# Start of the expert phase: full first gather issued earlier, expert 0's low weight parts split between VectorE and GPSIMD, and the second expert's list work moved later

A Trainium2 kernel in raw Bass, reviewed for correctness before it was run.

## The reference

~~~python
import numpy as np
import jax
import jax.numpy as jnp
def _softmax(x, axis=-1):
    return jax.nn.softmax(x, axis=axis)
def _gelu(x):
    return jax.nn.gelu(x, approximate=True)
def _silu(x):
    return jax.nn.silu(x)
def _sigmoid(x):
    return jax.nn.sigmoid(x)
def _layernorm(x, axis=-1, eps=1e-05):
    m = jnp.mean(x, axis=axis, keepdims=True)
    v = jnp.var(x, axis=axis, keepdims=True)
    return (x - m) / jnp.sqrt(v + eps)
def _scatter_add(tgt, idx, src, axis=0):
    return tgt.at[idx].add(src)
def _segment_sum(src, seg, n):
    return jax.ops.segment_sum(src, seg, n)
kernel_name = 'mk_seq_preln_d1_jaxref_r4_4f9719'
def setup_inputs(seed: int=0):
    np.random.seed(seed)
    _w = jnp.asarray
    def _L0_attn_setup():
        import jax, jax.numpy as jnp
        import numpy as np
        D_MODEL = 256
        N_HEADS = 16
        D_HEAD = D_MODEL // N_HEADS
        WINDOW = 64
        DILATION = 1
        GLOBAL_IDX = (0,)
        NEG_INF = float('-inf')
        def longformer_mask(seq_len):
            i = jnp.arange(seq_len)[:, None]
            j = jnp.arange(seq_len)[None, :]
            d = jnp.abs(i - j)
            window_ok = (d <= WINDOW) & (d % DILATION == 0)
            is_global = jnp.zeros((seq_len,), dtype=bool).at[jnp.array(GLOBAL_IDX)].set(True)
            global_ok = is_global[:, None] | is_global[None, :]
            return jnp.where(window_ok | global_ok, 0.0, NEG_INF).astype(jnp.float32)
        key = jax.random.key(seed)
        ks = jax.random.split(key, 9)
        s = 1.0 / np.sqrt(D_MODEL)
        inp = {'x': jax.random.normal(ks[0], (2, 512, D_MODEL), dtype=jnp.float32)}
        for n, kw, kb in (('q', ks[1], ks[2]), ('k', ks[3], ks[4]), ('v', ks[5], ks[6]), ('o', ks[7], ks[8])):
            inp['W' + n] = jax.random.uniform(kw, (D_MODEL, D_MODEL), jnp.float32, -s, s)
            inp['b' + n] = jax.random.uniform(kb, (D_MODEL,), jnp.float32, -s, s)
        return inp
    _L0_attn_in = _L0_attn_setup()
    def _L0_ffn_setup():
        import jax, jax.numpy as jnp
        import numpy as np
        E = 16
        F_C = 2.0
        D = 256
        I = 4 * D
        IS = 2 * D
        B, S = (4, 256)
        key = jax.random.key(seed)
        ks = jax.random.split(key, 8)
        w = 0.02
        return {'hidden_states': jax.random.normal(ks[0], (B, S, D), dtype=jnp.float32), 'gate_w': jax.random.normal(ks[1], (E, D), dtype=jnp.float32) * w, 'Wg': jax.random.normal(ks[2], (E, I, D), dtype=jnp.float32) * w, 'Wu': jax.random.normal(ks[3], (E, I, D), dtype=jnp.float32) * w, 'Wd': jax.random.normal(ks[4], (E, D, I), dtype=jnp.float32) * w, 'Sg': jax.random.normal(ks[5], (IS, D), dtype=jnp.float32) * w, 'Su': jax.random.normal(ks[6], (IS, D), dtype=jnp.float32) * w, 'Sd': jax.random.normal(ks[7], (D, IS), dtype=jnp.float32) * w}
    _L0_ffn_in = _L0_ffn_setup()
    _d = {'L0_attn_x': _L0_attn_in['x'], 'L0_attn_Wq': _L0_attn_in['Wq'], 'L0_attn_bq': _L0_attn_in['bq'], 'L0_attn_Wk': _L0_attn_in['Wk'], 'L0_attn_bk': _L0_attn_in['bk'], 'L0_attn_Wv': _L0_attn_in['Wv'], 'L0_attn_bv': _L0_attn_in['bv'], 'L0_attn_Wo': _L0_attn_in['Wo'], 'L0_attn_bo': _L0_attn_in['bo'], 'L0_ffn_gate_w': _L0_ffn_in['gate_w'], 'L0_ffn_Wg': _L0_ffn_in['Wg'], 'L0_ffn_Wu': _L0_ffn_in['Wu'], 'L0_ffn_Wd': _L0_ffn_in['Wd'], 'L0_ffn_Sg': _L0_ffn_in['Sg'], 'L0_ffn_Su': _L0_ffn_in['Su'], 'L0_ffn_Sd': _L0_ffn_in['Sd']}
    _x0 = _d['L0_attn_x']
    _d['L0_attn_x'] = jax.random.normal(jax.random.fold_in(jax.random.key(seed), 1), (8, 512, 256), dtype=_x0.dtype)
    del _x0
    return _d
def reference(L0_attn_x, L0_attn_Wq, L0_attn_bq, L0_attn_Wk, L0_attn_bk, L0_attn_Wv, L0_attn_bv, L0_attn_Wo, L0_attn_bo, L0_ffn_gate_w, L0_ffn_Wg, L0_ffn_Wu, L0_ffn_Wd, L0_ffn_Sg, L0_ffn_Su, L0_ffn_Sd):
    def _L0_attn_ref(x, Wq, bq, Wk, bk, Wv, bv, Wo, bo):
        import jax, jax.numpy as jnp
        import numpy as np
        D_MODEL = 256
        N_HEADS = 16
        D_HEAD = D_MODEL // N_HEADS
        WINDOW = 64
        DILATION = 1
        GLOBAL_IDX = (0,)
        NEG_INF = float('-inf')
        def longformer_mask(seq_len):
            i = jnp.arange(seq_len)[:, None]
            j = jnp.arange(seq_len)[None, :]
            d = jnp.abs(i - j)
            window_ok = (d <= WINDOW) & (d % DILATION == 0)
            is_global = jnp.zeros((seq_len,), dtype=bool).at[jnp.array(GLOBAL_IDX)].set(True)
            global_ok = is_global[:, None] | is_global[None, :]
            return jnp.where(window_ok | global_ok, 0.0, NEG_INF).astype(jnp.float32)
        B, S, _ = x.shape
        scale = D_HEAD ** (-0.5)
        def split_heads(t):
            return t.reshape(B, S, N_HEADS, D_HEAD).transpose(0, 2, 1, 3)
        Q = split_heads(x @ Wq + bq)
        K = split_heads(x @ Wk + bk)
        V = split_heads(x @ Wv + bv)
        scores = jnp.einsum('bhqd,bhkd->bhqk', Q, K) * scale
        scores = scores + longformer_mask(S)[None, None]
        attn = jax.nn.softmax(scores, axis=-1)
        out = jnp.einsum('bhqk,bhkd->bhqd', attn, V)
        out = out.transpose(0, 2, 1, 3).reshape(B, S, D_MODEL)
        return out @ Wo + bo
    def _L0_ffn_ref(hidden_states, gate_w, Wg, Wu, Wd, Sg, Su, Sd):
        import jax, jax.numpy as jnp
        import numpy as np
        E = 16
        F_C = 2.0
        D = 256
        I = 4 * D
        IS = 2 * D
        B, S = (4, 256)
        b, s, d = hidden_states.shape
        T = b * s
        C = int(T * F_C / E)
        flat_x = hidden_states.reshape(T, d)
        logits = flat_x @ gate_w.T
        scores = jax.nn.softmax(logits, axis=-1).T
        topk_weight, topk_idx = jax.lax.top_k(scores, C)
        xg = flat_x[topk_idx]
        g = jnp.einsum('ecd,eid->eci', xg, Wg)
        u = jnp.einsum('ecd,eid->eci', xg, Wu)
        h = jax.nn.gelu(g, approximate=False) * u
        eo = jnp.einsum('eci,edi->ecd', h, Wd)
        eo = eo * topk_weight[..., None]
        flat_out = jnp.zeros_like(flat_x).at[topk_idx.reshape(-1)].add(eo.reshape(-1, d))
        out = flat_out.reshape(b, s, d)
        sg = hidden_states @ Sg.T
        su = hidden_states @ Su.T
        shared = jax.nn.gelu(sg, approximate=False) * su @ Sd.T
        return out + shared
    x = L0_attn_x
    x = x + _L0_attn_ref(_layernorm(x, axis=-1), L0_attn_Wq, L0_attn_bq, L0_attn_Wk, L0_attn_bk, L0_attn_Wv, L0_attn_bv, L0_attn_Wo, L0_attn_bo)
    x = x + _L0_ffn_ref(_layernorm(x, axis=-1), L0_ffn_gate_w, L0_ffn_Wg, L0_ffn_Wu, L0_ffn_Wd, L0_ffn_Sg, L0_ffn_Su, L0_ffn_Sd)
    return x
_drawn_inputs = setup_inputs
def setup_inputs(seed=0):
    import zlib
    import numpy as np
    out = dict(_drawn_inputs(seed))
    spreads = {}
    factors = {'L0_attn_Wq': 4.519,
     'L0_attn_bq': 8.0,
     'L0_attn_Wk': 4.494,
     'L0_attn_bk': 64.0,
     'L0_ffn_gate_w': 8.0,
     'L0_ffn_Wg': 8.0,
     'L0_ffn_Wu': 8.0,
     'L0_ffn_Wd': 8.0,
     'L0_ffn_Sg': 8.0,
     'L0_ffn_Su': 8.0,
     'L0_ffn_Sd': 8.0}
    for name, (base, spread) in spreads.items():
        noise = np.random.default_rng([zlib.crc32(name.encode()), seed]).standard_normal(out[name].shape)
        drawn = base * np.exp(spread * noise) if base else spread * noise
        out[name] = jnp.asarray(drawn.astype(out[name].dtype))
    for name, factor in factors.items():
        out[name] = (out[name] * factor).astype(out[name].dtype)
    return out
~~~

## The kernel before

This version passed the check below.

Parts that the change does not touch are left out, as marked.

~~~python
from contextlib import ExitStack
import numpy as np
import concourse.bass as bass
from concourse import mybir
F32 = mybir.dt.float32
F32R = mybir.dt.float32r
BF16 = mybir.dt.bfloat16
I32 = mybir.dt.int32
U32 = mybir.dt.uint32
ALU = mybir.AluOpType
ACT = mybir.ActivationFunctionType
AX = mybir.AxisListType.X
P = 128
B, S, D = 8, 512, 256
T = B * S
NH, DH = 16, 16
WIN = 64
KD = D // P
NT = S // P
E, I, IS = 16, 1024, 512
CAP = T * 2 // E
BITS = 30
PER = BITS // (B - 2)
CT = CAP // P
KI, KS_ = I // P, IS // P
EPS = 1e-5
SCALE = DH ** -0.5
NEG = -1e30
HQ = 4
UB = NH // HQ
NU = B * UB
VW = 32
M_ROW = 96
RING = 3
SL = 5
ZC = P + 1
ZS = NT * ZC
LO = [0] + [P * i - WIN for i in range(1, NT)]
HI = [S] + [min(P * i + P + WIN, S) for i in range(1, NT)]
W = [h - l for l, h in zip(LO, HI)]
WZ = [w + 2 for w in W]
SIDE = ZC + 1
FAR = [0, WIN + SIDE, WIN, WIN]
UPPER = [0, SIDE, SIDE, ZC]
def three(h_l, h_r, l_l, l_r):
    return ((h_l, h_r), (h_l, l_r), (l_l, h_r))
def is_peeled(step, n):
    return isinstance(step, int) and step < n
def wait_alone(eng, tally, sem, value):
    eng.wait_ge(sem, value)
    eng.sem_inc(tally[eng.engine], 1)
def build(nc, d):
    with ExitStack() as ctx:
        def sem(name):
            return ctx.enter_context(nc.semaphore(name))
        def scratch(name, shape):
            return nc.dram_tensor(name, shape, F32).ap()
# ... lines 58 to 62 left out
        ident = ctx.enter_context(nc.sbuf_tensor("ident", [P, P], F32))
        bias = ctx.enter_context(nc.sbuf_tensor("bias_qk", [P, 2, KD], F32))
        eps = ctx.enter_context(nc.sbuf_tensor("eps", [P, 1], F32))
# ... lines 66 to 68 left out
        ks = att.enter_context(nc.sbuf_tensor("ks", [P, SL, HQ, ZS], F32R))
        qs = att.enter_context(nc.sbuf_tensor("qs", [P, SL, HQ, ZS], F32R))
        v = att.enter_context(nc.sbuf_tensor("v", [P, B * NT, D], F32))
        mask = att.enter_context(nc.sbuf_tensor("mask16", [P, S + WZ[1]], BF16))
        ident16 = att.enter_context(nc.sbuf_tensor("ident16", [P, P], BF16))
        qk_in = [sem(f"a_qk_in{s}") for s in range(SL)]
        qk = att.enter_context(nc.sbuf_tensor("qk", [P, 2, 4, KD, NT, ZC], F32R))
# ... lines 76 to 80 left out
def mlp(nc, d, sem, tally, ident, eps):
    TT = T // P
    with ExitStack() as ctx:
        def sb(name, shape, dt=F32):
            return ctx.enter_context(nc.sbuf_tensor(name, shape, dt))
# ... lines 86 to 94 left out
        with ExitStack() as early:
            ht_b = early.enter_context(nc.sbuf_tensor("ht_b", [P, 3, 2, KD, S], F32R))
# ... lines 97 to 100 left out
def project(nc, d, sem, tally, ident, bias, eps, ks, qs, vs, mask, ident16, qk_in, qk, out_s):
    with ExitStack() as ctx:
        def sb(name, shape, dt=F32):
            return ctx.enter_context(nc.sbuf_tensor(name, shape, dt))
# ... lines 105 to 117 left out
        ps_t = ctx.enter_context(nc.psum_tensor("ps_t", [P, KD, S], F32))
        ps_qk = ctx.enter_context(nc.psum_tensor("ps_qk", [P, 4, S], F32))
        ps_v = ctx.enter_context(nc.psum_tensor("ps_v", [P, 2, 2, D], F32))
# ... lines 121 to 141 left out
        with nc.Block() as block:
            @block.sync
            def _(sp):
# ... lines 145 to 152 left out
                sp.dma_start(m32[:], d["mask"]).then_inc(m_in, 16)
                def step(i, h, more):
                    b = i * 2 + h
                    if more:
# ... lines 157 to 190 left out
            def _(act):
# ... lines 192 to 209 left out
                hi_parts(0, 0)
                def step(b, h, first, more):
                    if more:
                        std_of(b + 1)
# ... lines 214 to 224 left out
            def _(dve):
                def norm(i, h, b, first):
# ... lines 227 to 229 left out
                    for t in range(NT):
                        wait_alone(dve, tally, stat_s, b * NT + (t + 1))
                        dve.bn_aggr(mv[:, t], stats[:, t]).then_inc(mv_s, 1)
                    dve.wait_ge(std_s, b + 1)
# ... lines 234 to 241 left out
                def lo_parts(b, h):
                    dve.wait_ge(thi_s, b + 1)
                    dve.tensor_tensor(xt_lo[:, h], ps_t[:], xt_hi[:, h].bitcast(F32),
                                      ALU.subtract).then_inc(tlo_s, 1)
                def qk_lo(b, h):
                    for n in range(4):
                        w, m = n // 2, n % 2
                        dve.wait_ge(qhi_s, b * 4 + (n + 1))
                        dve.scalar_tensor_tensor(out=qk[:, h, 2 * w + 1, m, :, 0:P], in0=ps_qk[:, n].rearrange("p (k i) -> p k i", i=P),
                                                 scalar=bias[:, w, m:m + 1], in1=qk[:, h, 2 * w, m, :, 0:P].bitcast(F32),
                                                 op0=ALU.add, op1=ALU.subtract).then_inc(qlo_s, 1)
                def v_out(b):
                    for n in range(2):
# ... lines 255 to 258 left out
                dve.wait_ge(whi, 1)
                dve.tensor_tensor(w_lo[:], w32[:], w_hi[:].bitcast(F32), ALU.subtract).then_inc(wlo, 1)
                lo_parts(0, 0)
                norm(0, 1, 1, True)
# ... lines 263 to 275 left out
            def _(pe):
# ... lines 277 to 312 left out
                pe.wait_ge(wlo, 1)
                def step(b, h, first, more):
                    q_and_k(b, h, first)
                    if more:
# ... lines 317 to 329 left out
def attend(nc, d, sem, tally, ks, qs, vs, mask, ident16, qk_in, qk_out):
    with ExitStack() as ctx:
        def sb(name, shape, dt=F32):
            return ctx.enter_context(nc.sbuf_tensor(name, shape, dt))
# ... lines 334 to 340 left out
        DC = NH * S // P
        den = sb("den", [P, DC])
        ps_s = ctx.enter_context(nc.psum_tensor("ps_s", [P, RING, S], F32))
        ps_p = ctx.enter_context(nc.psum_tensor("ps_p", [P, 2, 2, S], F32))
        ps_o = ctx.enter_context(nc.psum_tensor("ps_o", [P, S], F32))
# ... lines 346 to 362 left out
        SCORES = [(j, h) for j in range(NT) for h in range(HQ)]
        TJOBS = [(i, p) for i in range(NT) for p in range(HQ // 2)]
        SG, SJ = len(SCORES), len(TJOBS)
        N0 = P + WIN
        MK = P // 32
        LOADS, MROWS = 6, MK
# ... lines 369 to 374 left out
        with nc.Block() as block:
# ... lines 376 to 440 left out
            def _(dve):
                def maxima(u):
# ... lines 443 to 450 left out
                    m = mx[:, u % 2].rearrange("p h j -> p (h j)")
                    dve.tensor_scalar(nm[:, 0], m, -1.0, None, ALU.mult).then_inc(neg_s, 1)
                    dve.wait_ge(neg_s, 2 * u + 1)
                    dve.scalar_tensor_tensor(out=nm[:, 1], in0=m, scalar=-1.0, in1=nm[:, 0].bitcast(F32),
                                             op0=ALU.mult, op1=ALU.subtract).then_inc(neg_s, 1)
                    dve.wait_ge(neg_s, 2 * u + 2)
                    if u >= 2:
# ... lines 458 to 584 left out
def front(nc, d, sem, tally, ident, eps, group, wparts, pm, probs, seg_probs, cur, blk, before, lists, weights, ht_b):
    SWC = 2 * KD * IS + KS_ * D
    UG = UB // KD
    HC = 7
    GPS = 3
# ... lines 590 to 592 left out
    DC = NH * S // P
    with ExitStack() as ctx:
        def sb(name, shape, dt=F32):
            return ctx.enter_context(nc.sbuf_tensor(name, shape, dt))
# ... lines 597 to 629 left out
        with ExitStack() as late:
            def sl(name, shape):
                return late.enter_context(nc.sbuf_tensor(name, shape, F32))
# ... lines 633 to 640 left out
        rd = sb("rd", [P, KD, S])
        hn = sb("hn", [P, 2, NT, D])
        ot_hi = sb("ot_hi", [P, KD, S], F32R)
        ot_lo = sb("ot_lo", [P, KD, S], F32R)
        ps_gu = ctx.enter_context(nc.psum_tensor("ps_gu", [P, 2, S], F32))
        ps_y = ctx.enter_context(nc.psum_tensor("ps_y", [P, S], F32))
        ps_t = ctx.enter_context(nc.psum_tensor("ps_t3", [P, KD, S], F32))
        ps_w0 = ctx.enter_context(nc.psum_tensor("ps_w", [P, 2, D], F32))
        ps_n = ctx.enter_context(nc.psum_tensor("ps_n", [P, S], F32))
        ps_c = ctx.enter_context(nc.psum_tensor("ps_c", [P, S], F32))
        ps_w = [ps_w0[:], ps_c[:].rearrange("p (j n) -> p j n", j=2)]
        ps_g = ps_n[:, 64:64 + NT * E].rearrange("p (t e) -> p t e", t=NT)
        LIST = slice(16, 16 + lists.COLS)
# ... lines 654 to 705 left out
        SPLIT, NUMBERED = 3, 10
        def ht(b, part):
            return ht_b[:, b - 3, part] if 3 <= b < 6 else ht_a[:, b % 3, part]
        def up(w, n, k, m):
            o = (n * KD + k) * IS + m * P
            return w[:, o:o + P]
        def down(w, k):
            o = 2 * KD * IS + k * D
            return w[:, o:o + D]
        def y_bank(b, t):
            return ps_t[:, 0, 0:D] if b >= 2 and t % 2 else ps_y[:, 0:D]
        with nc.Block() as block:
            @block.sync
            def _(sp):
# ... lines 720 to 733 left out
                def store_hn(b):
                    sp.wait_ge(hn_s, b + 1)
                    sp.dma_start(d["hn"].rearrange("(b t p) n -> b p t n", t=NT, p=P)[b], hn[:, b % 2]).then_inc(hn_out[b % 2], 16)
                load_ot(0)
                load_rd(0)
# ... lines 739 to 760 left out
                sp.dma_start(bits_f[:], d["bits"]).then_inc(bits_in, 16)
                sp.dma_start(lists.iota32[:], d["iota"]).then_inc(lists.in_s, 16)
                sp.dma_start(lists.ids32[:], d["ids"]).then_inc(lists.in_s, 16)
                def store(b):
                    sp.wait_ge(yev_s, b * NT + NT)
# ... lines 766 to 770 left out
                for n in range(3):
                    weights.load(sp, d, 0, n)
                for b in range(4, B):
                    store(b)
# ... lines 775 to 777 left out
            def _(pool):
                def parts(b):
                    pool.wait_ge(othi_s, b + 1)
                    pool.tensor_tensor(ot_lo[:], ot[:, b % 2], ot_hi[:].bitcast(F32), ALU.subtract).then_inc(otlo_s, 1)
                def biased(b):
                    pool.wait_ge(x_in[b], 16)
                    xs = x1[:, b * NT:(b + 1) * NT]
                    pool.tensor_tensor(xs, xs, bo[:].unsqueeze(1).to_broadcast([P, NT, D]), ALU.add).then_inc(xb_s, 1)
                def low(g):
# ... lines 787 to 789 left out
                    pool.tensor_tensor(h_lo[:, g % HC], h32[:, g % 2], h_hi[:, g % HC].bitcast(F32),
                                       ALU.subtract).then_inc(hlo_s, 1)
                for dst, src in ((wo32, "Wo"), (ga32, "gate"), (bo[:], "bo")):
                    pool.dma_start(dst, d[src]).then_inc(w_in, 16)
# ... lines 794 to 800 left out
                pool.wait_ge(swhi, 1)
                pool.tensor_tensor(sw_lo[:], sw32, sw_hi[:].bitcast(F32), ALU.subtract).then_inc(swlo, 1)
                parts(2)
                biased(2)
# ... lines 805 to 817 left out
                biased(7)
                low(5)
                parts(7)
                low(6)
                low(7)
                for g in range(2 * KS_, GPS * KS_):
                    low(g)
                pool.wait_ge(soft_s, 5)
                pv = probs[:].rearrange("p q j e -> p (q j e)")
                w3 = wparts[:].rearrange("p t e c -> p (t e) c")
                rest = gl[:].rearrange("p q j e -> p (q j e)")
                pool.tensor_copy(w3[:, :, 0], pv).then_inc(w3_s, 1)
                pool.wait_ge(w3_s, 1)
                pool.tensor_tensor(rest, pv, w3[:, :, 0], ALU.subtract).then_inc(w3_s, 1)
                pool.wait_ge(w3_s, 2)
                pool.tensor_copy(w3[:, :, 1], rest).then_inc(w3_s, 1)
                pool.wait_ge(w3_s, 3)
                pool.tensor_tensor(w3[:, :, 2], rest, w3[:, :, 1], ALU.subtract).then_inc(w3_s, 1)
                pool.wait_ge(w3_s, 4)
                for h in range(2):
                    pool.wait_ge(hn_out[h], 16 * (B // 2))
                lists.gather(pool, tally, d["hn"], 0, 0, range(CT // 2))
            @block.scalar
            def _(act):
                def ot_part(b):
                    act.wait_ge(on_s, b + 1)
                    if b >= 1:
                        act.wait_ge(wo_s, b * 2)
                    act.activation(ot_hi[:], ot[:, b % 2], ACT.Copy).then_inc(othi_s, 1)
                def std_of(b):
                    act.wait_ge(mv_s, b * NT + NT)
                    act.activation(std[:], mv[:, :, 1], ACT.Sqrt, bias=eps[:, 0:1]).then_inc(std_s, 1)
                def ht_part(b):
                    act.wait_ge(tr_s, b + 1)
                    if b == 3:
                        act.wait_ge(swlo, 1)
                    if b >= 6:
                        act.wait_ge(up_s, (b - 5) * KS_)
                        act.wait_ge(gate_s, b - 5)
                    act.activation(ht(b, 0), ps_t[:], ACT.Copy).then_inc(hthi_s, 1)
                def gelu(g):
                    act.wait_ge(ga_s, g + 1)
                    if g >= 2:
# ... lines 861 to 924 left out
            def _(dve):
# ... lines 926 to 935 left out
                def norm(b):
                    for t in range(NT):
                        if t % 2 == 0:
                            wait_alone(dve, tally, x1_s, b * 2 + (t // 2 + 1))
                        dve.bn_stats(stats[:, t], x1[:, b * NT + t, :]).then_inc(stat_s, 1)
                    for t in range(NT):
                        wait_alone(dve, tally, stat_s, b * NT + (t + 1))
                        dve.bn_aggr(mv[:, t], stats[:, t]).then_inc(mv_s, 1)
                    dve.wait_ge(std_s, b + 1)
# ... lines 945 to 949 left out
                    for t in range(NT):
                        last = dve.tensor_scalar(hn[:, b % 2, t], x1[:, b * NT + t, :], mv[:, t, 0:1], rstd[:, t:t + 1],
                                                 ALU.subtract, ALU.mult)
                    last.then_inc(hn_s, 1)
                def ht_low(b):
                    dve.wait_ge(hthi_s, b + 1)
                    dve.tensor_tensor(ht(b, 1), ps_t[:], ht(b, 0).bitcast(F32), ALU.subtract).then_inc(htlo_s, 1)
                def keep(b):
                    dve.wait_ge(gate_s, b + 1)
# ... lines 959 to 965 left out
                def low(g):
                    dve.wait_ge(hhi_s, g + 1)
                    dve.tensor_tensor(h_lo[:, g % HC], h32[:, g % 2], h_hi[:, g % HC].bitcast(F32),
                                      ALU.subtract).then_inc(hlo_s, 1)
                def add_shared(b, t):
                    dve.wait_ge(y_s, b * NT + (t + 1))
# ... lines 972 to 975 left out
                def soften():
# ... lines 977 to 979 left out
                    dve.tensor_tensor(gl[:].rearrange(flat), logits[:].rearrange(flat),
                                      gmax[:].unsqueeze(2).to_broadcast(wide), ALU.subtract).then_inc(soft_s, 1)
                def share():
                    dve.wait_ge(ge_s, 1)
# ... lines 984 to 989 left out
                def begin_search():
                    dve.wait_ge(bits_in, 16)
                    dve.tensor_copy(bits_i[:], bits_f[:]).then_inc(init_s, 1)
                    dve.memset(cur[:], 0).then_inc(init_s, 1)
                    dve.wait_ge(lists.in_s, 32)
                    dve.tensor_copy(lists.iota[:], lists.iota32[:]).then_inc(lists.const_s, 1)
                    dve.tensor_copy(lists.ids[:], lists.ids32[:]).then_inc(lists.const_s, 1)
                    dve.wait_ge(seg_s, 1)
                    dve.tensor_copy(seg_probs[:], ps_c[:]).then_inc(segc_s, 1)
# ... lines 999 to 1001 left out
                def count(n):
                    dve.wait_ge(cand_s, n + 1)
                    dve.tensor_scalar(junk[:], seg_probs[:], cand[:].bitcast(F32), None, ALU.is_ge, ALU.add,
                                      accum_out=cnt[:]).then_inc(cnt_s, 1)
                def update(n):
# ... lines 1007 to 1017 left out
                n = [0]
                def done(ins):
                    n[0] += 1
                    ins.then_inc(place_s, 1)
                    dve.wait_ge(place_s, n[0])
                def split_chosen():
                    dve.wait_ge(cur_s, BITS)
                    thr = cur[:].bitcast(F32)
                    dve.tensor_scalar(above[:], seg_probs[:], thr, None, ALU.is_gt, ALU.add,
                                      accum_out=n_above[:]).then_inc(place_s, 1)
                    dve.tensor_scalar(equal[:], seg_probs[:], thr, None, ALU.is_equal, ALU.add,
                                      accum_out=n_equal[:]).then_inc(place_s, 1)
                    dve.memset(zero[:], 0.0).then_inc(place_s, 1)
                    n[0] = SPLIT
                    dve.wait_ge(place_s, SPLIT)
                    done(dve.tensor_tensor_scan(run[:], equal[:], zero[:], 0.0, ALU.add, ALU.add))
                def choose_equal():
                    dve.wait_ge(seg_n_s, 2)
                    done(dve.tensor_scalar(need[:], ps_n[:, 0:1], -1.0, float(CAP), ALU.mult, ALU.add))
                    done(dve.tensor_scalar(need[:], need[:], ps_n[:, 1:2], None, ALU.subtract))
                    done(dve.scalar_tensor_tensor(out=equal[:], in0=run[:], scalar=need[:, 0:1], in1=equal[:],
                                                  op0=ALU.is_le, op1=ALU.mult))
                    done(dve.tensor_tensor(above[:], above[:], equal[:], ALU.add))
                def number():
                    done(dve.tensor_tensor_scan(run[:], above[:], zero[:], 0.0, ALU.add, ALU.add))
                    done(dve.tensor_copy(n_sel[:], run[:, S - 1:S]))
                    assert n[0] == NUMBERED
# ... lines 1045 to 1048 left out
                def to_tokens():
                    dve.wait_ge(seg_n_s, 4)
                    done(dve.tensor_copy(slot1[:], ps_c[:]))
                    for c in range(1, CT):
                        dve.tensor_scalar(past[:, c], slot1[:], float(c * P), None, ALU.is_gt).then_inc(place_s, 1)
                    n[0] += CT - 1
                    dve.wait_ge(place_s, n[0])
# ... lines 1056 to 1066 left out
                dve.wait_ge(whi, 2)
                dve.tensor_tensor(wo_lo[:], wo32, wo_hi[:].bitcast(F32), ALU.subtract).then_inc(wlo, 1)
                dve.tensor_tensor(ga_lo[:], ga32, ga_hi[:].bitcast(F32), ALU.subtract).then_inc(wlo, 1)
                divide(1)
                dve.wait_ge(den_in, 16)
# ... lines 1072 to 1175 left out
                add_shared(b - 1, 3)
                dve.wait_ge(lists.const_s, 2)
                dve.wait_ge(w3_s, 4)
                lists.make_rhs(dve, 0)
# ... lines 1180 to 1184 left out
            def _(pe):
# ... lines 1186 to 1241 left out
                def down_tile(b, t):
                    if b * NT + t >= 1:
                        pe.wait_ge(yev_s, b * NT + t - (b >= 2 and t > 0))
                    if (b, t) == (2, 1):
                        pe.wait_ge(htlo_s, B)
# ... lines 1247 to 1376 left out
                for t in range(NT):
                    down_tile(B - 1, t)
                lists.product(pe, 0, ps_n[:, LIST])
class ExpertLists:
    COLS = CT * 5
    PARTS = 4
    SLOTS = 3
    TILES = T // P
    def __init__(self, nc, stack, sem, pm, group, wparts):
        def sb(name, shape, dt=F32):
            return stack.enter_context(nc.sbuf_tensor(name, shape, dt))
# ... lines 1388 to 1428 left out
    def take(self, dve, e, s, bank):
# ... lines 1430 to 1436 left out
        dve.tensor_tensor(self.wt[:, s], self.wsum[:], self.lst[:, :, 4], ALU.add).then_inc(self.wt_s, 1)
    def gather(self, pool, tally, rows, e, s, tiles=range(CT)):
        wait_alone(pool, tally, self.idx_s, e + 1)
        for c in tiles:
            pool.indirect_dma_start(self.xg[:, c], None, rows, bass.IndirectOffsetOnAxis(ap=self.idx[:, s, c:c + 1], axis=0)
                                    ).then_inc(self.xg_in, 16)
class ExpertWeights:
    COLS = 3 * KD * I
    STEP = COLS // KI
    def __init__(self, nc, stack, sem):
        self.w32 = stack.enter_context(nc.sbuf_tensor("w32", [P, self.COLS], F32))
        self.in_s = [sem(f"e_w_in{n}") for n in range(3)]
        self.hi_s = sem("e_whi")
        self.lo_s = sem("e_wlo")
    def place_parts(self, nc, stack):
        self.hi = stack.enter_context(nc.sbuf_tensor("w_hi", [P, 2, self.COLS], F32R))
        self.lo = stack.enter_context(nc.sbuf_tensor("w_lo", [P, 2, self.COLS], F32R))
    def load(self, sp, d, e, n):
        cs = slice(n * KD * I, (n + 1) * KD * I)
        sp.dma_start(self.w32[:, cs], d["We"][e, :, cs]).then_inc(self.in_s[n], 16)
    def hi_part(self, act, e, s, m):
        for n in range(m * self.STEP // (KD * I), (m * self.STEP + self.STEP - 1) // (KD * I) + 1):
            act.wait_ge(self.in_s[n], e * 16 + 16)
        cs = slice(m * self.STEP, (m + 1) * self.STEP)
        act.activation(self.hi[:, s, cs], self.w32[:, cs], ACT.Copy).then_inc(self.hi_s, 1)
    def lo_part(self, eng, e, s, m):
        eng.wait_ge(self.hi_s, e * KI + (m + 1))
        cs = slice(m * self.STEP, (m + 1) * self.STEP)
        eng.tensor_tensor(self.lo[:, s, cs], self.w32[:, cs], self.hi[:, s, cs].bitcast(F32),
                          ALU.subtract).then_inc(self.lo_s, 1)
def experts(nc, d, sem, tally, ident, lists, weights):
    w_hi, w_lo, wlo_s = weights.hi, weights.lo, weights.lo_s
    with ExitStack() as ctx:
        def sb(name, shape, dt=F32):
            return ctx.enter_context(nc.sbuf_tensor(name, shape, dt))
        def up(w, s, n, k, m):
            o = (n * KD + k) * I + m * P
            return w[:, s, o:o + P]
        def down(w, s, k):
            o = 2 * KD * I + k * D
            return w[:, s, o:o + D]
        xg, wt, idx = lists.xg, lists.wt, lists.idx
        SLOTS = lists.SLOTS
        LISTED, MOVED, HB = 1, 6, 3
        xt_hi = sb("xt_hi6", [P, KD, CAP], F32R)
        xt_lo = sb("xt_lo6", [P, KD, CAP], F32R)
        ge = sb("ge6", [P, 2, CAP])
        h32 = sb("h326", [P, HB, CAP])
        h_hi = sb("h_hi6", [P, KI, CAP], F32R)
        h_lo = sb("h_lo6", [P, KI, CAP], F32R)
        ys = sb("ys", [P, 2, CT, D])
        ps_gu = ctx.enter_context(nc.psum_tensor("ps_gu6", [P, 2, 2, CAP], F32))
        ps_y = ctx.enter_context(nc.psum_tensor("ps_y6", [P, 2, S], F32))
        ps_t = ctx.enter_context(nc.psum_tensor("ps_t6", [P, KD, CAP], F32))
        tr_s = sem("e_tr")
        xhi_s = sem("e_xhi")
        xlo_s = sem("e_xlo")
        gu_s = sem("e_gu")
        gelu_s = sem("e_gelu")
        h_s = sem("e_h")
        hhi_s = sem("e_hhi")
        hlo_s = sem("e_hlo")
        y_s = sem("e_y")
        ys_s = sem("e_ys")
        sc_s = sem("e_scatter")
        def steps_of(w):
            return -(-(w + 1) * KD * I // weights.STEP)
        with nc.Block() as block:
            @block.sync
            def _(sp):
                for e in range(1, E):
                    for n in range(3):
                        sp.wait_ge(wlo_s, (e - 1) * KI + steps_of(n))
                        weights.load(sp, d, e, n)
            @block.gpsimd
            def _(pool):
                lists.gather(pool, tally, d["hn"], 0, 0, range(CT // 2, CT))
                for e in range(E):
                    for m in range(KI):
                        pool.wait_ge(hhi_s, e * KI + (m + 1))
                        pool.tensor_tensor(h_lo[:, m], h32[:, (e * KI + m) % HB], h_hi[:, m].bitcast(F32),
                                           ALU.subtract).then_inc(hlo_s, 1)
                        if m == LISTED and e + 1 < E:
                            wait_alone(pool, tally, tr_s, e + 1)
                            lists.gather(pool, tally, d["hn"], e + 1, (e + 1) % SLOTS)
                    for c in range(CT):
                        wait_alone(pool, tally, ys_s, e * CT + (c + 1))
                        if c == 0 and e > 0:
                            wait_alone(pool, tally, sc_s, e * (16 * CT))
                        pool.indirect_dma_start(d["out"], bass.IndirectOffsetOnAxis(ap=idx[:, e % SLOTS, c:c + 1], axis=0),
                                                ys[:, e % 2, c], None, compute_op=ALU.add).then_inc(sc_s, 16)
                pool.wait_ge(sc_s, E * 16 * CT)
            @block.scalar
            def _(act):
                def x_hi(e):
                    act.wait_ge(tr_s, e + 1)
                    for k in range(KD):
                        act.activation(xt_hi[:, k], ps_t[:, k], ACT.Copy).then_inc(xhi_s, 1)
                for m in range(KI):
                    weights.hi_part(act, 0, 0, m)
                x_hi(0)
                for e in range(E):
                    s, more = e % 2, e + 1 < E
                    for m in range(KI):
                        act.wait_ge(gu_s, e * KI + (m + 1))
                        if e > 0 or m >= 2:
                            act.wait_ge(h_s, e * KI + (m - 1))
                        act.activation(ge[:, m % 2], ps_gu[:, m % 2, 0], ACT.Gelu).then_inc(gelu_s, 1)
                        if e > 0 and m == 0:
                            act.wait_ge(y_s, e * CT)
                        if more and m < KI - 1:
                            weights.hi_part(act, e + 1, 1 - s, m)
                        act.wait_ge(h_s, e * KI + (m + 1))
                        act.activation(h_hi[:, m], h32[:, (e * KI + m) % HB], ACT.Copy).then_inc(hhi_s, 1)
                    if more:
                        weights.hi_part(act, e + 1, 1 - s, KI - 1)
                        x_hi(e + 1)
                    for c in range(CT):
                        act.wait_ge(y_s, e * CT + (c + 1))
                        if c == 0:
                            act.wait_ge(lists.wt_s, e + 1)
                            if e > 1:
                                act.wait_ge(sc_s, (e - 1) * (16 * CT))
                        act.activation(ys[:, s, c], ps_y[:, c % 2, 0:D], ACT.Copy,
                                       scale=wt[:, e % SLOTS, c:c + 1]).then_inc(ys_s, 1)
            @block.vector
            def _(dve):
                def prepare_list(e):
                    lists.make_rhs(dve, e)
                    for c in range(lists.PARTS):
                        lists.make_hot(dve, e, c)
                def x_lo(e):
                    for k in range(KD):
                        dve.wait_ge(xhi_s, e * KD + (k + 1))
                        last = dve.tensor_tensor(xt_lo[:, k], ps_t[:, k], xt_hi[:, k].bitcast(F32), ALU.subtract)
                    last.then_inc(xlo_s, 1)
                for m in range(steps_of(1)):
                    weights.lo_part(dve, 0, 0, m)
                x_lo(0)
                for m in range(steps_of(1), KI):
                    weights.lo_part(dve, 0, 0, m)
                prepare_list(1)
                for e in range(E):
                    s, more = e % 2, e + 1 < E
                    for m in range(KI):
                        dve.wait_ge(gelu_s, e * KI + (m + 1))
                        if e * KI + m >= HB:
                            dve.wait_ge(hlo_s, e * KI + m + 1 - HB)
                        dve.tensor_tensor(h32[:, (e * KI + m) % HB], ge[:, m % 2], ps_gu[:, m % 2, 1], ALU.mult).then_inc(h_s, 1)
                        if m == LISTED and more:
                            if e > 1:
                                dve.wait_ge(sc_s, (e - 1) * (16 * CT))
                                dve.wait_ge(ys_s, (e - 1) * CT)
                            lists.take(dve, e + 1, (e + 1) % SLOTS, ps_t[:, 0, 0:lists.COLS])
                        if more:
                            weights.lo_part(dve, e + 1, 1 - s, m)
                    if more:
                        x_lo(e + 1)
                    if e + 2 < E:
                        prepare_list(e + 2)
            @block.tensor
            def _(pe):
                def transposes(e):
                    pe.wait_ge(lists.xg_in, e * (16 * CT) + 16 * CT)
                    for k in range(KD):
                        for c in range(CT):
                            last = pe.transpose(ps_t[:, k, c * P:(c + 1) * P], xg[:, c, k * P:(k + 1) * P], ident[:])
                    last.then_inc(tr_s, 1)
                transposes(0)
                for e in range(E):
                    s, more = e % 2, e + 1 < E
                    pe.wait_ge(wlo_s, e * KI + steps_of(1))
                    pe.wait_ge(xlo_s, e + 1)
                    for m in range(KI):
                        if e > 0 or m >= 2:
                            pe.wait_ge(h_s, e * KI + (m - 1))
                        for n in range(2):
                            c = 0
                            for k in range(KD):
                                for l, r in three(up(w_hi, s, n, k, m), xt_hi[:, k], up(w_lo, s, n, k, m), xt_lo[:, k]):
                                    last = pe.matmul(ps_gu[:, m % 2, n], l, r, start=c == 0, stop=c == 3 * KD - 1)
                                    c += 1
                        last.then_inc(gu_s, 1)
                        if m == (0 if e else LISTED) and more:
                            lists.product(pe, e + 1, ps_t[:, 0, 0:lists.COLS])
                        if m == MOVED and more:
                            pe.wait_ge(lists.lst_s, e + 2)
                            transposes(e + 1)
                    pe.wait_ge(wlo_s, e * KI + KI)
                    def contract(t, ks):
                        ts = slice(t * P, (t + 1) * P)
                        for k in ks:
                            if t == 0:
                                pe.wait_ge(hlo_s, e * KI + (k + 1))
                            c = 3 * k
                            for l, r in three(h_hi[:, k, ts], down(w_hi, s, k), h_lo[:, k, ts], down(w_lo, s, k)):
                                last = pe.matmul(ps_y[:, t % 2, 0:D], l, r, start=c == 0, stop=c == 3 * KI - 1)
                                c += 1
                        return last
                    if e > 0:
                        pe.wait_ge(ys_s, e * CT)
                    contract(0, range(KI - 1))
                    contract(1, range(KI - 1))
                    contract(0, range(KI - 1, KI)).then_inc(y_s, 1)
                    contract(1, range(KI - 1, KI)).then_inc(y_s, 1)
# ... lines 1642 to 1644 left out
_OUT = ((B, S, D), "float32")
def _mask():
    p = np.arange(P)[:, None]
    c = np.arange(S)[None]
    near = np.abs(p - c) <= WIN
    first = np.where(near | (p == 0) | (c == 0), 0.0, NEG)
    z = np.arange(WZ[1])[None]
    far = z % ZC == WIN
    c = z - (z > WIN) - (z > WIN + ZC)
    rest = np.where(far | ((c >= p) & (c <= p + 2 * WIN)), 0.0, NEG)
    return np.concatenate([first, rest], 1).astype(np.float32)
def _layouts(a):
    def rows(w):
        return np.ascontiguousarray(w.reshape(-1, P, w.shape[-1]).transpose(1, 0, 2))
    def rows_e(w):
        return np.ascontiguousarray(w.reshape(w.shape[0], -1, P, w.shape[-1]).transpose(0, 2, 1, 3))
    g = {k.split("_", 2)[-1]: np.asarray(v) for k, v in a.items()}
    out = {"x": np.ascontiguousarray(g["x"].reshape(B, NT, P, D).transpose(0, 2, 1, 3))}
    def by_step(w):
        return np.ascontiguousarray(w.reshape(-1, UB, HQ, DH).transpose(0, 1, 3, 2).reshape(w.shape))
    out["Wv"] = rows(g["Wv"])
    out["Wo"] = rows(g["Wo"].reshape(KD, UB // KD, HQ, DH, D).transpose(0, 3, 1, 2, 4).reshape(NH * DH, D))
# ... lines 1667 to 1677 left out
    p = np.arange(P)
    same = p[:, None] % E == p[None] % E
    out["blk"] = same.astype(np.float32)
    out["before"] = (same & (p[:, None] < p[None])).astype(np.float32)
    bits = [2.0 ** (BITS - 1 - n) for n in range(BITS)] + [0.0]
    out["bits"] = np.ascontiguousarray(np.broadcast_to(np.array(bits, np.float32), (P, len(bits))))
    out["iota"] = np.ascontiguousarray(np.broadcast_to(p.astype(np.float32), (P, P)))
    tiles = np.arange(T // P).reshape(B, NT).T.reshape(-1)
    ids = np.stack(np.broadcast_arrays(tiles[None], p[:, None]), -1)
    out["ids"] = np.ascontiguousarray(ids.astype(np.float32))
    return out
def program(nc, arrays):
    d = {}
    for name, a in arrays.items():
        d[name] = nc.dram_tensor(f"in_{name}", a.shape, F32, kind="ExternalInput").ap()
    d["out"] = nc.dram_tensor("out", (T, D), F32, kind="ExternalOutput").ap()
    build(nc, d)
def kernel(**inputs):
# ... lines 1696 to 1700 left out
    r = _run(nc, [{f"in_{k}": v for k, v in arrays.items()}], core_ids=[0])
    return r.results[0]["out"].reshape(B, S, D)
~~~

## The change

The change shortens the ramp into the expert phase. All four token tiles of expert 0 are gathered at the end of `front`, which frees GPSIMD at the start of `experts` to compute low weight steps 1 and 4 while VectorE computes the others. GPSIMD reports through its own semaphore `first_lo`, and VectorE passes those two steps on to `wlo_s`, so that semaphore keeps a single incrementing engine. The list of expert 1 is prepared inside the first expert's loop, with its product, take and gather moved to step `LATE`.

~~~diff
--- before.py
+++ after.py
@@ -835,9 +835,9 @@
                 pool.tensor_tensor(w3[:, :, 2], rest, w3[:, :, 1], ALU.subtract).then_inc(w3_s, 1)
                 pool.wait_ge(w3_s, 4)
                 for h in range(2):
                     pool.wait_ge(hn_out[h], 16 * (B // 2))
-                lists.gather(pool, tally, d["hn"], 0, 0, range(CT // 2))
+                lists.gather(pool, tally, d["hn"], 0, 0)
             @block.scalar
             def _(act):
                 def ot_part(b):
                     act.wait_ge(on_s, b + 1)
@@ -1458,13 +1458,13 @@
         for n in range(m * self.STEP // (KD * I), (m * self.STEP + self.STEP - 1) // (KD * I) + 1):
             act.wait_ge(self.in_s[n], e * 16 + 16)
         cs = slice(m * self.STEP, (m + 1) * self.STEP)
         act.activation(self.hi[:, s, cs], self.w32[:, cs], ACT.Copy).then_inc(self.hi_s, 1)
-    def lo_part(self, eng, e, s, m):
+    def lo_part(self, eng, e, s, m, done=None):
         eng.wait_ge(self.hi_s, e * KI + (m + 1))
         cs = slice(m * self.STEP, (m + 1) * self.STEP)
         eng.tensor_tensor(self.lo[:, s, cs], self.w32[:, cs], self.hi[:, s, cs].bitcast(F32),
-                          ALU.subtract).then_inc(self.lo_s, 1)
+                          ALU.subtract).then_inc(self.lo_s if done is None else done, 1)
 def experts(nc, d, sem, tally, ident, lists, weights):
     w_hi, w_lo, wlo_s = weights.hi, weights.lo, weights.lo_s
     with ExitStack() as ctx:
         def sb(name, shape, dt=F32):
@@ -1476,9 +1476,10 @@
             o = 2 * KD * I + k * D
             return w[:, s, o:o + D]
         xg, wt, idx = lists.xg, lists.wt, lists.idx
         SLOTS = lists.SLOTS
-        LISTED, MOVED, HB = 1, 6, 3
+        LISTED, LATE, MOVED, HB = 1, 2, 6, 3
+        FIRST_POOL = (1, 4)
         xt_hi = sb("xt_hi6", [P, KD, CAP], F32R)
         xt_lo = sb("xt_lo6", [P, KD, CAP], F32R)
         ge = sb("ge6", [P, 2, CAP])
         h32 = sb("h326", [P, HB, CAP])
@@ -1498,10 +1499,13 @@
         hlo_s = sem("e_hlo")
         y_s = sem("e_y")
         ys_s = sem("e_ys")
         sc_s = sem("e_scatter")
+        first_lo = sem("e_first_lo")
         def steps_of(w):
             return -(-(w + 1) * KD * I // weights.STEP)
+        def listed(e):
+            return LISTED if e else LATE
         with nc.Block() as block:
             @block.sync
             def _(sp):
                 for e in range(1, E):
@@ -1509,15 +1513,16 @@
                         sp.wait_ge(wlo_s, (e - 1) * KI + steps_of(n))
                         weights.load(sp, d, e, n)
             @block.gpsimd
             def _(pool):
-                lists.gather(pool, tally, d["hn"], 0, 0, range(CT // 2, CT))
+                for m in FIRST_POOL:
+                    weights.lo_part(pool, 0, 0, m, first_lo)
                 for e in range(E):
                     for m in range(KI):
                         pool.wait_ge(hhi_s, e * KI + (m + 1))
                         pool.tensor_tensor(h_lo[:, m], h32[:, (e * KI + m) % HB], h_hi[:, m].bitcast(F32),
                                            ALU.subtract).then_inc(hlo_s, 1)
-                        if m == LISTED and e + 1 < E:
+                        if m == listed(e) and e + 1 < E:
                             wait_alone(pool, tally, tr_s, e + 1)
                             lists.gather(pool, tally, d["hn"], e + 1, (e + 1) % SLOTS)
                     for c in range(CT):
                         wait_alone(pool, tally, ys_s, e * CT + (c + 1))
@@ -1570,25 +1575,29 @@
                         dve.wait_ge(xhi_s, e * KD + (k + 1))
                         last = dve.tensor_tensor(xt_lo[:, k], ps_t[:, k], xt_hi[:, k].bitcast(F32), ALU.subtract)
                     last.then_inc(xlo_s, 1)
                 for m in range(steps_of(1)):
-                    weights.lo_part(dve, 0, 0, m)
+                    if m not in FIRST_POOL:
+                        weights.lo_part(dve, 0, 0, m)
                 x_lo(0)
+                wait_alone(dve, tally, first_lo, len(FIRST_POOL))
+                dve.sem_inc(wlo_s, len(FIRST_POOL))
                 for m in range(steps_of(1), KI):
                     weights.lo_part(dve, 0, 0, m)
-                prepare_list(1)
                 for e in range(E):
                     s, more = e % 2, e + 1 < E
                     for m in range(KI):
                         dve.wait_ge(gelu_s, e * KI + (m + 1))
                         if e * KI + m >= HB:
                             dve.wait_ge(hlo_s, e * KI + m + 1 - HB)
                         dve.tensor_tensor(h32[:, (e * KI + m) % HB], ge[:, m % 2], ps_gu[:, m % 2, 1], ALU.mult).then_inc(h_s, 1)
-                        if m == LISTED and more:
+                        if m == listed(e) and more:
                             if e > 1:
                                 dve.wait_ge(sc_s, (e - 1) * (16 * CT))
                                 dve.wait_ge(ys_s, (e - 1) * CT)
                             lists.take(dve, e + 1, (e + 1) % SLOTS, ps_t[:, 0, 0:lists.COLS])
+                        if e == 0 and m == 0:
+                            prepare_list(1)
                         if more:
                             weights.lo_part(dve, e + 1, 1 - s, m)
                     if more:
                         x_lo(e + 1)
@@ -1616,9 +1625,9 @@
                                 for l, r in three(up(w_hi, s, n, k, m), xt_hi[:, k], up(w_lo, s, n, k, m), xt_lo[:, k]):
                                     last = pe.matmul(ps_gu[:, m % 2, n], l, r, start=c == 0, stop=c == 3 * KD - 1)
                                     c += 1
                         last.then_inc(gu_s, 1)
-                        if m == (0 if e else LISTED) and more:
+                        if m == (0 if e else LATE) and more:
                             lists.product(pe, e + 1, ps_t[:, 0, 0:lists.COLS])
                         if m == MOVED and more:
                             pe.wait_ge(lists.lst_s, e + 2)
                             transposes(e + 1)
~~~

## The check

The check is the build for the chip, then a run in the instruction-level simulator with its race detector on. The run must end, and the outputs must be finite and agree with the reference within bounds. The ways it can end:

A. it passes
B. a data race: two accesses to the same memory (SBUF, PSUM or DRAM) that nothing orders, a PSUM bank conflict among them
C. a semaphore race: a wait that different increments can meet, or an increment or clear that is not ordered with a wait and can change what the wait sees
D. deadlock or hang: instructions wait on each other for ever, whether the build finds the cycle, the simulator stops, or the run times out
E. NaN or inf turns up in an output or on the way
F. wrong values: finite, but they differ from the reference by more than the check allows
G. a read of memory that was never written or still holds another tile's data, or an access out of bounds
H. the build refuses the kernel: no space, an operand or instruction that the hardware rules do not allow, or a check of the builder such as low-precision accumulation
I. the chip stops the program with an error

## The review, before the run

**Low weight parts and `wlo_s` (riskiest).** `COLS` is 6144 and `STEP` is 768, so `steps_of` gives 3, 6 and 8. Previously VectorE produced steps 0 to 7 in order. A value of v on `wlo_s` therefore meant that steps 0 to v-1 had finished reading `w32`.

Now VectorE runs steps 0, 2, 3 and 5, each adding 1, then `x_lo(0)`. It then waits for `first_lo` at 2, adds 2, and runs steps 6 and 7. The total is still 8, but the prefix meaning is lost below 6.

Two consumers use the semaphore:

- TensorE waits at `e * KI + steps_of(1)`, which is 6 for expert 0. The four VectorE steps plus the added 2 are all needed, so its reads of `w_lo` are covered.
- SyncE waits at `(e - 1) * KI + steps_of(n)`. For e=1, n=0 this is 3, and VectorE steps 0, 2 and 3 meet it alone. SyncE then issues `weights.load(sp, d, 1, 0)`, which writes `w32[:, 0:2048]`. GPSIMD's step 1 reads `w32[:, 768:1536]`, inside that range, and signals only `first_lo`. VectorE waits for `first_lo` only after `x_lo(0)`, later than the third increment.

No other path orders GPSIMD's step 1 before that DMA:

- VectorE step 3 waits for `hi_s` at 4, which covers ScalarE's reads of the range.
- ScalarE's `hi_part` waits only for the loads, and nothing there waits for GPSIMD.

Estimated times with all engines starting together: ScalarE steps take about 0.83 µs, VectorE steps about 0.96 µs, and the two-input GPSIMD step about 1.7 µs. GPSIMD would end step 1 near 3.4 µs and `wlo_s` would reach 3 near 4.3 µs. The values may therefore come out right, but a margin of time is not an order, and a detector that follows semaphores should report the pair.

The n=1 load (wait 6) and the n=2 load (wait 8) come after VectorE's wait on `first_lo`, so step 4 is covered.

**`dve.sem_inc(wlo_s, len(FIRST_POOL))`.** This is a sequencer instruction. If it runs ahead of queued VectorE work, SyncE's wait at 3 could also be met by step 0 plus 2. That is a second weakness of the same threshold. TensorE's wait at 6 is not affected, because step 6 follows the increment in program order.

**Full gather in `front`.** `hn_out` is waited for on both slots, and `gather` waits for `idx_s` at 1. The four DMAs bring `xg_in` to 64, which is what `transposes(0)` waits for. Safe.

**`ps_t` bank 0.** TensorE waits for `xlo_s` at 1 before the step loop, so ScalarE's and VectorE's reads of transposes(0) end before the product at m=2 writes 20 columns. VectorE's take also moves to m=2, and transposes(1) at m=6 waits for `lst_s` at 2. Safe.

**Deadlock around the moved list.** VectorE increments `h_s` for m=0 before `prepare_list(1)`. TensorE's step 2 needs `h_s` at 1, so it can reach the product even if the hot buffers must be recycled. VectorE's take at m=2 needs that product but nothing from GPSIMD's later steps. GPSIMD's gather at m=2 then gets `idx_s`. VectorE at m=3 needs `hlo_s` at 1, already given. No cycle.

**Later experts.** `listed(e)` is 1 for e>0, as before. The load thresholds for e≥2 count VectorE's ordered steps only. Slots and scatter waits are unchanged.

**Shapes, dtypes, numerics.** GPSIMD performs the same fp32 subtraction into F32R that it already does for `h_lo`. Its operands are all in SBUF. Nothing unwritten is read, and one semaphore is added.

The place that deserves the least trust is SyncE's wait at 3 against GPSIMD's step 1.

Chances: A 7%, B 84%, C 5%, D 1%, E 0.5%, F 1%, G 0.5%, H 0.8%, I 0.2%.
Forecast: B

## The result

The version failed with a data race.

~~~text
RaceCondition: Single-core race (core 0)
WRITE(w32) without proper synchronization with prior op READ(w32) which is Pool instruction #449, but this WRITE is only synchronized with Pool instructions through #448. The current op is SDMA packets on HWDGE queue of SP (qSPDynamicHW) engines 0,1,2,3,4,5,6,7,8,9,10,11,12,13,14,15 (#454 on engine 0).
Prior Instruction I-10294 :  PL TensorTensor wait:S[e_whi]>=2 out=[dt.float32r@w_lo_set+768:[[12288, 128], [1, 768]]] in=[dt.float32@w32_set+768:[[6144, 128], [1, 768]], dt.float32@w_hi_set+768:[[12288, 128], [1, 768]]] op=AluOpType.subtract  update:S[e_first_lo]++1
Current Instruction I-10202 :  SP DMACopy wait:S[e_wlo]>=3 out=[dt.float32@w32_set:[[6144, 128], [1, 2048]]] in=[dt.float32@in_We_set+786432:[[6144, 128], [1, 2048]]] queue=qSPDynamicHW mode=Copy oob_is_err=True cce_op=AluOpType.bypass single_packet=False ant_dge_precooked=True  update:S[e_w_in0]+=16
~~~

## The repair

A later version passed the same check. Against the failing version:

~~~diff
--- before.py
+++ after.py
@@ -1453,38 +1453,37 @@
         self.lo = stack.enter_context(nc.sbuf_tensor("w_lo", [P, 2, self.COLS], F32R))
     def load(self, sp, d, e, n):
         cs = slice(n * KD * I, (n + 1) * KD * I)
         sp.dma_start(self.w32[:, cs], d["We"][e, :, cs]).then_inc(self.in_s[n], 16)
     def hi_part(self, act, e, s, m):
         for n in range(m * self.STEP // (KD * I), (m * self.STEP + self.STEP - 1) // (KD * I) + 1):
             act.wait_ge(self.in_s[n], e * 16 + 16)
         cs = slice(m * self.STEP, (m + 1) * self.STEP)
         act.activation(self.hi[:, s, cs], self.w32[:, cs], ACT.Copy).then_inc(self.hi_s, 1)
-    def lo_part(self, eng, e, s, m, done=None):
+    def lo_part(self, eng, e, s, m):
         eng.wait_ge(self.hi_s, e * KI + (m + 1))
         cs = slice(m * self.STEP, (m + 1) * self.STEP)
         eng.tensor_tensor(self.lo[:, s, cs], self.w32[:, cs], self.hi[:, s, cs].bitcast(F32),
-                          ALU.subtract).then_inc(self.lo_s if done is None else done, 1)
+                          ALU.subtract).then_inc(self.lo_s, 1)
 def experts(nc, d, sem, tally, ident, lists, weights):
     w_hi, w_lo, wlo_s = weights.hi, weights.lo, weights.lo_s
     with ExitStack() as ctx:
         def sb(name, shape, dt=F32):
             return ctx.enter_context(nc.sbuf_tensor(name, shape, dt))
         def up(w, s, n, k, m):
             o = (n * KD + k) * I + m * P
             return w[:, s, o:o + P]
         def down(w, s, k):
             o = 2 * KD * I + k * D
             return w[:, s, o:o + D]
         xg, wt, idx = lists.xg, lists.wt, lists.idx
         SLOTS = lists.SLOTS
         LISTED, LATE, MOVED, HB = 1, 2, 6, 3
-        FIRST_POOL = (1, 4)
         xt_hi = sb("xt_hi6", [P, KD, CAP], F32R)
         xt_lo = sb("xt_lo6", [P, KD, CAP], F32R)
         ge = sb("ge6", [P, 2, CAP])
         h32 = sb("h326", [P, HB, CAP])
         h_hi = sb("h_hi6", [P, KI, CAP], F32R)
         h_lo = sb("h_lo6", [P, KI, CAP], F32R)
         ys = sb("ys", [P, 2, CT, D])
         ps_gu = ctx.enter_context(nc.psum_tensor("ps_gu6", [P, 2, 2, CAP], F32))
         ps_y = ctx.enter_context(nc.psum_tensor("ps_y6", [P, 2, S], F32))
@@ -1494,34 +1493,31 @@
         xlo_s = sem("e_xlo")
         gu_s = sem("e_gu")
         gelu_s = sem("e_gelu")
         h_s = sem("e_h")
         hhi_s = sem("e_hhi")
         hlo_s = sem("e_hlo")
         y_s = sem("e_y")
         ys_s = sem("e_ys")
         sc_s = sem("e_scatter")
-        first_lo = sem("e_first_lo")
         def steps_of(w):
             return -(-(w + 1) * KD * I // weights.STEP)
         def listed(e):
             return LISTED if e else LATE
         with nc.Block() as block:
             @block.sync
             def _(sp):
                 for e in range(1, E):
                     for n in range(3):
                         sp.wait_ge(wlo_s, (e - 1) * KI + steps_of(n))
                         weights.load(sp, d, e, n)
             @block.gpsimd
             def _(pool):
-                for m in FIRST_POOL:
-                    weights.lo_part(pool, 0, 0, m, first_lo)
                 for e in range(E):
                     for m in range(KI):
                         pool.wait_ge(hhi_s, e * KI + (m + 1))
                         pool.tensor_tensor(h_lo[:, m], h32[:, (e * KI + m) % HB], h_hi[:, m].bitcast(F32),
                                            ALU.subtract).then_inc(hlo_s, 1)
                         if m == listed(e) and e + 1 < E:
                             wait_alone(pool, tally, tr_s, e + 1)
                             lists.gather(pool, tally, d["hn"], e + 1, (e + 1) % SLOTS)
                     for c in range(CT):
@@ -1570,23 +1566,20 @@
                     lists.make_rhs(dve, e)
                     for c in range(lists.PARTS):
                         lists.make_hot(dve, e, c)
                 def x_lo(e):
                     for k in range(KD):
                         dve.wait_ge(xhi_s, e * KD + (k + 1))
                         last = dve.tensor_tensor(xt_lo[:, k], ps_t[:, k], xt_hi[:, k].bitcast(F32), ALU.subtract)
                     last.then_inc(xlo_s, 1)
                 for m in range(steps_of(1)):
-                    if m not in FIRST_POOL:
-                        weights.lo_part(dve, 0, 0, m)
+                    weights.lo_part(dve, 0, 0, m)
                 x_lo(0)
-                wait_alone(dve, tally, first_lo, len(FIRST_POOL))
-                dve.sem_inc(wlo_s, len(FIRST_POOL))
                 for m in range(steps_of(1), KI):
                     weights.lo_part(dve, 0, 0, m)
                 for e in range(E):
                     s, more = e % 2, e + 1 < E
                     for m in range(KI):
                         dve.wait_ge(gelu_s, e * KI + (m + 1))
                         if e * KI + m >= HB:
                             dve.wait_ge(hlo_s, e * KI + m + 1 - HB)
                         dve.tensor_tensor(h32[:, (e * KI + m) % HB], ge[:, m % 2], ps_gu[:, m % 2, 1], ALU.mult).then_inc(h_s, 1)
~~~

## Which parts matter

Each of these was run through the same check:

- only the part of the repair at lines 1466 to 1466 (from `ALU.subtract).then_inc(self.lo_s if done is None else done, 1)`) of the failing version: failed with a semaphore race ("SemaphoreRace: SP (I-10202) waits for semaphore $168 e_wlo >= 3, which can be met by DVE (I-12296) (incremented it to 1), Pool (I-10294) (incremented it to 2), DVE (I-12298) (incremented it to 3) and also by DVE (I-12296) (incremented it to 1), DVE (I-12298) (incremented it to 3), DVE (I-12300) (incremented it to 4): on hardware the wait may pass after either.")
- only the part of the repair at lines 1517 to 1518 (from `for m in FIRST_POOL:`) of the failing version: deadlocked ("DeadlockException: Deadlock detected! / simulate(): machine quiescent with 14 timeline(s) still parked — deadlock: /   core 0 I-10204: parked on SemWait { wait: SyncWait { sync_type: semaphore, id: 168, ant_name: Some("e_wlo"), wait_mode: sem_ge_imm, wait_value: Some(6), wait_reg: None }, receive_overhead_ns: 0 }")
- only the part of the repair at lines 1579 to 1583 (from `if m not in FIRST_POOL:`) of the failing version: failed with a data race ("RaceCondition: Single-core race (core 0) / WRITE(w_lo) without proper synchronization with prior op WRITE(w_lo) which is DVE instruction #1688, but this WRITE is only synchronized with DVE instructions through #1686. / Prior Instruction I-12298 : DVE TensorTensor wait:S[e_whi]>=2 out=[dt.float32r@w_lo_set+768:[[12288, 128], [1, 768]]] in=[dt.float32@w32_set+768:[[6144, 128], [1, 768]], dt.float32@w_hi_set+768:[[12288, 128], [1, 768]]] op=AluOpType.subtract  update:S[e_wlo]++1")
- the repair without its part at lines 1462 to 1462 (from `def lo_part(self, eng, e, s, m, done=None):`) of the failing version: passed the check
- the repair without its part at lines 1481 to 1481 (from `FIRST_POOL = (1, 4)`) of the failing version: passed the check
- the repair without its part at lines 1503 to 1503 (from `first_lo = sem("e_first_lo")`) of the failing version: passed the check

## Why

**The fault.** `w32` is a staging buffer, refilled by SyncE under `sp.wait_ge(wlo_s, (e - 1) * KI + steps_of(n))`. For e=1, n=0 that wait is 3. It stands for "low steps 0, 1 and 2 have finished reading columns 0 to 2303", which covers the 2048 columns that the load overwrites. The meaning holds only while the steps count on `wlo_s` in order.

The change took steps 1 and 4 out of that count. `weights.lo_part(pool, 0, 0, m, first_lo)` reads `w32` on GPSIMD and increments only `first_lo`. VectorE runs steps 0, 2, 3 and 5, so steps 0, 2 and 3 bring `wlo_s` to 3. VectorE looks at `first_lo` only later, at `wait_alone(dve, tally, first_lo, len(FIRST_POOL))`, after step 5 and `x_lo(0)`.

**The tool's message.**
- The prior read is the Pool instruction with `wait:S[e_whi]>=2` and `w32_set+768`. Step m waits for `hi_s` at m+1, so this is step 1, columns 768 to 1535.
- The current write waits for `S[e_wlo]>=3`, writes 2048 columns from 0 and reads `in_We_set+786432`. That offset is 128 × 6144, one expert, so this is the n=0 load of expert 1.
- The write is ordered behind Pool instructions through #448, and the read is #449. Nothing SyncE has observed includes `first_lo`.

The n=1 and n=2 loads wait for 6 and 8. Both values need the two counts that VectorE adds after its wait on `first_lo`, so step 4's read is ordered.

**The repair.** VectorE takes back all of steps 0 to 5, the GPSIMD loop goes, the wait on `first_lo` and the `sem_inc` go, and `lo_part` again always increments `lo_s`. A value of 3 then means that steps 0, 1 and 2 are finished. This restores the missing order, so it is a cure. It gives up the split of work between the engines.

**What the part runs show.**
- Line 1466 alone sends GPSIMD's increments to `wlo_s`. The wait at 3 can then be met by different sets, and the check reports a semaphore race.
- Lines 1517 to 1518 alone remove the only incrementer of `first_lo`. VectorE comes to its `first_lo` wait before its `sem_inc`, with `wlo_s` at 4, and stays there. The printed waiter needs `e_wlo` at 6.
- Lines 1579 to 1583 alone make VectorE repeat steps that GPSIMD still does, and `w_lo` is written twice without order.
- Removing the `done` parameter, `FIRST_POOL` and the `first_lo` semaphore is tidying. The repair passed without each of those three edits.

The full gather in `front`, `LATE`, `listed` and the moved `prepare_list(1)` remain in the passing version and have no part in the fault.

**Not settled.** The two-part combinations were not run. A smaller repair that keeps the split would make the n=0 load of expert 1 wait for `wlo_s` at 6 (not run). It is also not shown whether the checker would go on to object to the sequencer-issued `dve.sem_inc`.

## On a chip

The hazard is real on a chip: if GPSIMD fell far enough behind, expert 1's weights could land in `w32` before step 1 had finished reading it, and expert 0's low weight parts would come out finite but wrong, with nothing in the code to raise an error. This rests on the code and on the Trainium skill's page "Trainium Architecture — The Big Picture", by which engines are independent and only semaphores order them; whether the timing would ever let it happen is not shown.

## The review in hindsight

The forecast was right, and so was the cause. The deciding step was to list which steps make up each threshold of `wlo_s`: "VectorE steps 0, 2 and 3 meet it alone". Checking the column ranges then paired SyncE's n=0 load with GPSIMD's step 1, the same two instructions that the tool named. Refusing to let an apparent time margin stand for an order kept the conclusion firm.

The time estimate itself has a flaw. It treats the VectorE and GPSIMD steps as running side by side at full speed. Both are `tensor_tensor` with two SBUF inputs, and the Trainium skill's page "SBUF — State Buffer" says that such a VectorE instruction and a GPSIMD instruction that reads SBUF contend: whichever starts second waits until the first ends. The figures of 3.4 and 4.3 µs are therefore weak, though the verdict did not depend on them.

The second weakness, that `sem_inc` might run ahead of queued VectorE work, was not reported by any run above.

## What to carry to other kernels

When some steps of a counted sequence move to another engine, list for every wait on that counter which steps can make up its value. A threshold that meant "the first three are done" can come to mean "three others are done", and a buffer refilled on that threshold is then overwritten under a reader. Adding the missing counts later, after a wait for the other engine, can protect only thresholds that cannot be reached without them. Letting both engines increment the one semaphore did not mend it here: the part run that did so failed with a semaphore race, because different increments could meet the wait at 3.
